# A change to a kernel

A Trainium2 kernel in raw Bass. Each change is traced through the code before it is run; then its result is given, and at the end why.

## The inputs

The reference program's inputs, by name, type and shape:

~~~text
x: float32 [15625, 64]
src: int32 [250000]
dst: int32 [250000]
edge_weight: float32 [250000]
L1_gnn_W_self1: float32 [64, 64]
L1_gnn_W_neigh1: float32 [64, 64]
L1_gnn_b1: float32 [64]
L1_gnn_W_self2: float32 [64, 64]
L1_gnn_W_neigh2: float32 [64, 64]
L1_gnn_b2: float32 [64]
~~~

## The kernel

This version passes the check below. Parts that the changes do not touch are left out, as marked.

~~~python
from contextlib import ExitStack
import numpy as np
import concourse.bass as bass
from concourse import mybir
F32 = mybir.dt.float32
I32 = mybir.dt.int32
U16 = mybir.dt.uint16
BF16 = mybir.dt.bfloat16
ALU = mybir.AluOpType
ACT = mybir.ActivationFunctionType
AX = mybir.AxisListType
P = 128
N, D, E = 15625, 64, 250000
LIGHT, SAGE = 3, 2
LAYERS = LIGHT + SAGE
EPS = 1e-5
SB = 2
BN = SB * P
NB = -(-N // BN)
G = NB * SB
WHOLE = N // P
NPAD = G * P
ROWS = -(-E // P)
FULL = E // P
LAST = E - FULL * P
CH = 16
EXTRAS, HEAD = 64, 128
ITEMS = ROWS + EXTRAS
CHUNKS = ITEMS // CH
TAIL = ITEMS - CHUNKS * CH
SETS = -(-ITEMS // P)
SLOTS = SETS * P
RING = 128
RCH = RING // CH
IDX = 4
HOTS = 8
LOOKAHEAD = 4
BANKS = 4
LOADS = 4
COUNT_P, COUNT_F = 125, E // 125
COUNTS = EXTRAS + 2
DVE_COUNTS = 40
EXTRAS_AT = 6
BUFS = 4
NOWHERE = 1 << 20
DB = 4
STEPS = G // DB
Q = 4
LEAD = 6
PART = [0, 48, 88, 112, G]
# ... lines 51 to 53 left out
XNODES = 3
TOTAL = 2
def used(q):
    return sum(CH if c < CHUNKS else TAIL for c in range(q, CHUNKS + 1, RCH)) * 16
def build_program(nc, x, src, dst, edge_weight, w_self1, w_neigh1, b1, w_self2, w_neigh2, b2, out):
    table = [x] + [nc.dram_tensor(f"table{l}", (NPAD, D), F32, kind="Internal").ap() for l in range(1, LAYERS)]
    table_p = [None] + [t.rearrange("(p g) d -> p g d", p=P) for t in table[1:]]
    edges = nc.dram_tensor("edges", (ROWS, 3 * P), I32, kind="Internal").ap()
    edges_a = edges.rearrange("r (a e) -> r a e", a=3)
    by_block = nc.dram_tensor("by_block", (3 * E, 1), I32, kind="Internal").ap()
    by_block_a = by_block.rearrange("(a e) o -> a (e o)", a=3)
    ctx = ExitStack()
    with ctx:
        def sb(name, shape, dt=F32):
            return ctx.enter_context(nc.sbuf_tensor(name, shape, dt))
        def ps(name, shape, dt=F32):
            return ctx.enter_context(nc.psum_tensor(name, shape, dt))
        def sem(name):
            return ctx.enter_context(nc.semaphore(name))
        nodes = sb("nodes", [P, 4, G, D])
        degree = sb("degree", [P, G])
        src_t = sb("src_t", [P, SLOTS], U16)
        edge_t = sb("edge_t", [P, SLOTS, 2])
        item_regs = sb("item_regs", [1, SLOTS], U16)
        index = sb("index", [P, IDX, CH], I32)
# ... lines 79 to 121 left out
        src_x = room[:, at:at + SLOTS // 2].bitcast(U16)
# ... lines 123 to 127 left out
        low, high = low.bitcast(I32), high.bitcast(I32)
        dst_rel = nodes[:, TOTAL, :, :].rearrange("p g d -> p (g d)")[:, 0:SLOTS].rearrange("p (k e) -> p k e", k=SETS)
        extra_f = nodes[0:EXTRAS, TOTAL, :, :].rearrange("p g d -> p (g d)")[:, SLOTS:SLOTS + 5 * P].rearrange("p (a e) -> p a e", a=5)
        next_dst = sb("next_dst", [COUNT_P, 1], I32)
        falls = sb("falls", [P, 2])
        unsorted_i = sb("unsorted_i", [1, 1], I32)
        before = hot[:, 0, 0:P]
        reached = hot[:, 1, 0:NB + 1]
        inside = hot[:, 2, 0:NB]
# ... lines 137 to 150 left out
        dve_chain = sem("dve_chain")
        src_split, src_done, src_T, src_tab = (sem(n) for n in ("src_split", "src_done", "src_T", "src_tab"))
        falls_set, falls_sum, order_known, next_in = (sem(n) for n in ("falls_set", "falls_sum", "order_known", "next_in"))
        before_set, sort_chain, sort_count, edge_in, inside_set, ranked, placed, row_sorted, resorted = (
# ... lines 155 to 164 left out
        cleared = sem("cleared")
        layer_in = sem("layer_in")
        idx_ready = sem("idx_ready")
        landed = [sem(f"landed{q}") for q in range(RCH)]
        cols_in = sem("cols_in")
        hot_ready = sem("hot_ready")
        items_done = sem("items_done")
        bank_free = sem("bank_free")
        deg_added, summed = sem("deg_added"), sem("summed")
        paced = sem("paced")
        centred, squared, var_set, std_set, normed = (sem(n) for n in ("centred", "squared", "var_set", "std_set", "normed"))
        own_ready, self_turned, self_copied, self_done, self_out = (
# ... lines 177 to 182 left out
        def steps(eng, body):
            with eng.Fori(0, STEPS // 2) as two:
                body(two * 2, 0)
                body(two * 2 + 1, 1)
            body(STEPS - 1, 0)
        def if_unsorted(eng):
            eng.wait_ge(order_known, 1)
            return eng.If(eng.value_load(unsorted_i[0:1, 0:1], min_val=0, max_val=E) > 0)
        def each_row(eng, body):
            with eng.Fori(0, FULL) as r:
                body(r, P)
            body(FULL, LAST)
        @block.sync
        def _(sp):
            sp.dma_start(dst_i, dst.rearrange("(p f) -> p f", p=COUNT_P)).then_inc(dst_in, 16)
            sp.dma_start(next_dst[0:COUNT_P - 1, :], dst.rearrange("(p f) -> p f", p=COUNT_P)[1:COUNT_P, 0:1],
                         allow_slow_non_contiguous=True).then_inc(next_in, 16)
            def load_rows(a, list_, signal):
                head = min(HEAD, P)
                sp.dma_start(rows[:, a, 0, :], list_[0:head * P].rearrange("(p e) -> p e", e=P)).then_inc(signal, 16)
                sp.dma_start(rows[EXTRAS:P, a, 1, :], list_[HEAD * P:(HEAD + P - EXTRAS) * P].rearrange("(p e) -> p e", e=P)).then_inc(signal, 16)
                r0, r1 = 2 * P - EXTRAS, (SETS - 1) * P - EXTRAS
                sp.dma_start(rows[:, a, 2:SETS - 1, :], list_[r0 * P:r1 * P].rearrange("(k p e) -> p k e", p=P, e=P)).then_inc(signal, 16)
                sp.dma_start(rows[0:FULL - r1, a, SETS - 1, :], list_[r1 * P:FULL * P].rearrange("(r e) -> r e", e=P)).then_inc(signal, 16)
                sp.dma_start(rows[FULL - r1:FULL - r1 + 1, a, SETS - 1, 0:LAST],
                             list_[FULL * P:E].rearrange("(r e) -> r e", r=1)).then_inc(signal, 16)
            lists = (src, dst, edge_weight.bitcast(I32))
# ... lines 210 to 218 left out
            sp.dma_start(edges_a[FULL:ROWS, :, :], tail).then_inc(edges_out, 16)
            with if_unsorted(sp):
                def load(r, n):
                    for a, arr in enumerate((src, dst, edge_weight.bitcast(I32))):
                        sp.wait_ge(row_sorted, r + 1)
                        at = bass.ds(r * P, n)
                        sp.dma_start(edge_e[0:n, a:a + 1], arr[at].rearrange("(p o) -> p o", o=1)).then_inc(edge_in, 16)
                each_row(sp, load)
# ... lines 227 to 233 left out
                sp.wait_ge(resorted, 16 * 21)
            sp.wait_ge(src_T, 2 * SETS // 4)
            sp.wait_ge(pads_set, 7)
            sp.dma_start(nodes[:, XNODES, 0:WHOLE, :], x[0:WHOLE * P, :].rearrange("(g p) d -> p g d", p=P)).then_inc(x_in, 16)
# ... lines 238 to 245 left out
            for l in range(LAYERS):
                for q in range(Q):
                    if l == LIGHT - 1:
                        sp.wait_ge(normed, q + 1)
                        sp.dma_start(table_p[LIGHT][:, PART[q]:PART[q + 1], :],
                                     nodes[:, TOTAL, PART[q]:PART[q + 1], :]).then_inc(layer_in, 16)
                    if l == LIGHT:
                        sp.wait_ge(hidden_ready, PART[q + 1] // DB)
                        sp.dma_start(table_p[LIGHT + 1][:, PART[q]:PART[q + 1], :],
                                     nodes[:, XNODES, PART[q]:PART[q + 1], :]).then_inc(layer_in, 16)
                    if l == LIGHT + 1:
                        sp.wait_ge(normed, Q + q + 1)
                        g0, g1 = PART[q], min(PART[q + 1], WHOLE)
                        sp.dma_start(out[g0 * P:g1 * P, :].rearrange("(g p) d -> p g d", p=P),
                                     nodes[:, TOTAL, g0:g1, :]).then_inc(out_done, 16)
            sp.dma_start(out[WHOLE * P:N, :], nodes[0:N - WHOLE * P, TOTAL, WHOLE, :]).then_inc(out_done, 16)
            sp.wait_ge(out_done, 16 * (Q + 1))
            sp.wait_ge(layer_in, 16 * Q * (LAYERS - 1))
        @block.gpsimd
        def _(pool):
            for a, fill in enumerate((0, NOWHERE, 0)):
                pool.memset(rows[0:EXTRAS, a, 1, :], 0).then_inc(pads_set, 1)
                pool.memset(rows[:, a, SETS - 1, :], fill).then_inc(pads_set, 1)
            for a, fill in enumerate((0, NOWHERE, 0)):
                pool.memset(tail[:, a, :], fill).then_inc(tail_set, 1)
            pool.memset(nodes[:, XNODES, WHOLE:G, :], 0.0).then_inc(pads_set, 1)
            pool.iota(iota_i, [[1, BN]], base=0, channel_multiplier=0).then_inc(iota_set, 1)
            pool.memset(ident[:, :], 0.0).then_inc(ident_set, 1)
            pool.wait_ge(ident_set, 1)
            pool.affine_select(out=ident[:, :], in_=ident[:, :], compare_op=ALU.not_equal, fill=1.0, base=0,
                               pattern=[[-1, P]], channel_multiplier=1).then_inc(ident_set, 1)
            pool.iota(block_i[:, :], [[BN, NB]], base=0, channel_multiplier=0).then_inc(item_set, 1)
            pool.iota(lane_i[:, :], [[1, 1]], base=1, channel_multiplier=1).then_inc(item_set, 1)
            with if_unsorted(pool):
                pool.memset(before, 0.0).then_inc(before_set, 1)
                pool.wait_ge(before_set, 1)
                pool.affine_select(out=before, in_=before, compare_op=ALU.is_ge, fill=1.0, base=0,
                                   pattern=[[-1, P]], channel_multiplier=1).then_inc(before_set, 1)
                pool.sem_inc(row_sorted, 1)
                def scatter(r, n):
                    pool.wait_ge(placed, r + 1)
                    pool.sem_inc(paced, 1)
                    for a in range(3):
                        pool.indirect_dma_start(by_block, bass.IndirectOffsetOnAxis(place_i[0:n, a:a + 1], axis=0),
                                                edge_e[0:n, a:a + 1], None).then_inc(scattered[a], 16)
                    for a in range(3):
                        pool.wait_ge(scattered[a], r * 16 + 16)
                    pool.sem_inc(row_sorted, 1)
                each_row(pool, scatter)
                pool.wait_ge(resorted, 16 * 21)
            def gather_chunk(layer, c, q, first=False, n=CH):
                pool.wait_ge(idx_ready, c + (layer * (CHUNKS + 1) + 1))
                if not first:
                    pool.wait_ge(items_done, c * CH + (layer * ITEMS + CH - RING + HOTS))
                    pool.sem_inc(paced, 1)
                for j in range(n):
                    pool.indirect_dma_start(msg[:, q * CH + j, 0:D], None, table[layer],
                                            bass.IndirectOffsetOnAxis(index[:, q % IDX, j:j + 1], axis=0)
                                            ).then_inc(landed[q], 16)
            for l in range(LAYERS):
                if l:
                    pool.wait_ge(layer_in, l * Q * 16)
                for q in range(RCH):
                    if l == 0 and q == EXTRAS_AT:
                        pool.wait_ge(edges_out, 64)
                        pool.wait_ge(extra_known, 1)
                        pool.sem_inc(paced, 1)
                        pool.indirect_dma_start(extra, None, edges, bass.IndirectOffsetOnAxis(extra_row[:, :], axis=0)).then_inc(extra_in, 16)
                    gather_chunk(l, q, q, first=True)
                with pool.Fori(1, CHUNKS // RCH) as turn:
                    for q in range(RCH):
                        gather_chunk(l, turn * RCH + q, q)
                for c in range(CHUNKS // RCH * RCH, CHUNKS):
                    gather_chunk(l, c, c % RCH)
                gather_chunk(l, CHUNKS, CHUNKS % RCH, n=TAIL)
                if l >= LIGHT:
                    half = l - LIGHT
                    if half == 0:
                        pool.wait_ge(degrees_known, 1)
                    pool.wait_ge(bank_free, (l + 1) * ITEMS + BANKS)
                    def means(n, h):
                        pool.wait_ge(mean_turned, n + (half * STEPS + 1))
                        gs = bass.ds(n * DB, DB)
                        pool.tensor_tensor(mean[:, h, :].rearrange("p (g d) -> p g d", g=DB), nodes[:, half, gs, :],
                                           rdeg[:, gs].unsqueeze(2).to_broadcast([P, DB, D]), ALU.mult).then_inc(mean_ready, 1)
                    steps(pool, means)
        @block.tensor
        def _(pe):
            pe.wait_ge(falls_set, 1)
            nc.tensor.matmul(stage[2][:, 0:2], ones[:, :], falls[:, :], start=True, stop=True).then_inc(falls_sum, 1)
            with if_unsorted(pe):
                pe.wait_ge(sort_count, 1)
                nc.tensor.matmul(stage[0][:, 0:NB + 1], ones[:, :], count[:, 0:NB + 1], start=True, stop=True).then_inc(ranked, 1)
                pe.wait_ge(before_set, 2)
                def rank_edges(r, n):
                    pe.wait_ge(inside_set, r + 1)
                    nc.tensor.matmul(stage[0][0:n, 0:NB], before[0:n, 0:n], inside[0:n, :], start=True, stop=True)
                    nc.tensor.matmul(stage[1][:, 0:NB], ones[0:n, :], inside[0:n, :], start=True, stop=True).then_inc(ranked, 1)
                each_row(pe, rank_edges)
            pe.wait_ge(ident_set, 2)
            for four in range(2 * SETS // 4):
                if four % (SETS // 4) == 0:
                    pe.wait_ge(src_done, 1 + four // (SETS // 4))
                rows_f = src_f if four < SETS // 4 else high.bitcast(F32)
                if four >= 2:
                    pe.wait_ge(src_tab, four - 1)
                for k in range(4):
                    c = (four % (SETS // 4) * 4 + k) * P
                    tr = nc.tensor.transpose(stage[four % 2][:, k * P:(k + 1) * P], rows_f[:, c:c + P], ident[:, :])
                tr.then_inc(src_T, 1)
            for two in range(SETS // 2):
                pe.wait_ge(rel_done, 1)
                if two >= BANKS:
# ... lines 359 to 363 left out
            pe.wait_ge(regs_ready, 1)
            nc.tensor.transpose(stage[2][0:SETS, 0:P], regs_f[:, :], ident[:, :]).then_inc(regs_T, 1)
            pe.wait_ge(counted, 2)
            nc.tensor.matmul(stage[0][0:1, 0:NB + 1], ones[:, 0:1], count[:, 0:NB + 1], start=True, stop=True)
            nc.tensor.matmul(stage[0][0:EXTRAS, P:P + 1], count[:, 1:EXTRAS + 1], ones[:, 0:1], start=True, stop=True).then_inc(edge_sum, 1)
            pe.wait_ge(extra_done, 1)
            for a in range(4):
                tr = nc.tensor.transpose(stage[1][:, a * EXTRAS:(a + 1) * EXTRAS],
                                         extra[:, 2 * P:3 * P].bitcast(F32) if a == 3 else extra_f[:, a, :], ident[0:EXTRAS, 0:EXTRAS])
            tr.then_inc(extra_T, 1)
            def sum_chunk(layer, width, c, q, n=CH):
                i = c * CH + layer * ITEMS
                if n == CH:
                    pe.wait_ge(landed[q], (c - q) * (16 * CH // RCH) + (layer * used(q) + 16 * CH))
                else:
                    pe.wait_ge(landed[q], layer * used(q) + used(q))
                for j in range(n):
                    if j % 2 == 0:
                        pe.wait_ge(bank_free, i + (j + 2))
                        pe.wait_ge(hot_ready, i + (j + 2))
                    for g in range(SB):
                        mm = nc.tensor.matmul(sums[j % BANKS][:, g * width:(g + 1) * width],
                                              hot[:, j % HOTS, g * P:(g + 1) * P],
                                              msg[:, q * CH + j, 0:width], start=True, stop=True)
                    mm.then_inc(items_done, 1)
            def sum_layer(layer, width):
                with pe.Fori(0, CHUNKS // RCH) as turn:
                    for q in range(RCH):
                        sum_chunk(layer, width, turn * RCH + q, q)
                for c in range(CHUNKS // RCH * RCH, CHUNKS):
                    sum_chunk(layer, width, c, c % RCH)
                sum_chunk(layer, width, CHUNKS, CHUNKS % RCH, n=TAIL)
            def turn_self(l, n):
                pe.wait_ge(own_ready, n + (l * STEPS + 1))
                for two in range(DB // 2):
                    tr = nc.tensor.transpose(stage[0][:, two * P:(two + 1) * P], own[:, two * P:(two + 1) * P], ident[:, :])
                tr.then_inc(self_turned, 1)
            def product_self(l, n):
                pe.wait_ge(self_copied, n + (l * STEPS + 1))
                pe.wait_ge(self_out, n + (l * STEPS + 1))
                nc.tensor.matmul(stage[2][:, 0:DB * D], ones[0:1, :], bias[:, l, :, :].rearrange("p g d -> p (g d)"),
                                 start=True, stop=False)
                if l == 1:
                    nc.tensor.matmul(stage[2][:, 0:DB * D], ident[:, :],
                                     nodes[:, TOTAL, bass.ds(n * DB, DB), :].rearrange("p g d -> p (g d)"),
                                     start=False, stop=False)
                for two in range(DB // 2):
                    mm = nc.tensor.matmul(stage[2][:, two * P:(two + 1) * P], turned[:, 0, two * P:(two + 1) * P],
                                          weights[:, l, 0, :], start=False, stop=two == DB // 2 - 1)
                mm.then_inc(self_done, 1)
            def sage_layer(l, width):
                layer = LIGHT + l
                def step(n, q):
                    for k in range(4):
                        sum_chunk(layer, width, n * 4 + k, q + k)
                    product_self(l, n)
                turn_self(l, 0)
                with pe.Fori(0, STEPS // 2) as two:
                    step(two * 2, 0)
                    turn_self(l, two * 2 + 1)
                    step(two * 2 + 1, 4)
                    turn_self(l, two * 2 + 2)
                step(STEPS - 1, (STEPS - 1) % 2 * 4)
                for c in (CHUNKS - 2, CHUNKS - 1):
                    sum_chunk(layer, width, c, c % RCH)
                sum_chunk(layer, width, CHUNKS, CHUNKS % RCH, n=TAIL)
            def dense(l):
                def turn_over(n, h):
                    t = n + l * STEPS
                    pe.wait_ge(mean_ready, t + 1)
                    pe.wait_ge(mean_copied, t + 1)
                    for two in range(DB // 2):
                        tr = nc.tensor.transpose(stage[h][:, two * P:(two + 1) * P], mean[:, h, two * P:(two + 1) * P], ident[:, :])
                    tr.then_inc(mean_turned, 1)
                def product(n, h):
                    t = n + l * STEPS
                    pe.wait_ge(mean_copied, t + 3)
                    pe.wait_ge(dense_out, t + 1)
                    for two in range(DB // 2):
                        mm = nc.tensor.matmul(sums[h][:, two * P:(two + 1) * P], turned[:, h, two * P:(two + 1) * P],
                                              weights[:, l, 1, :], start=True, stop=True)
                    mm.then_inc(dense_done, 1)
                turn_over(0, 0)
                with pe.Fori(0, STEPS // 2) as two:
                    turn_over(two * 2 + 1, 1)
                    product(two * 2, 0)
                    turn_over(two * 2 + 2, 0)
                    product(two * 2 + 1, 1)
                product(STEPS - 1, 0)
            with pe.Fori(0, LIGHT) as l:
                sum_layer(l, D)
            pe.wait_ge(par_in, 16 * 2 * (4 + DB))
            pe.wait_ge(normed, Q)
            sage_layer(0, D + 1)
            dense(0)
            pe.wait_ge(hidden_ready, STEPS)
            sage_layer(1, D)
            dense(1)
        @block.scalar
        def _(act):
            def node_row(n):
                return nodes[:, n, :, :].rearrange("p g d -> p (g d)")
            def clear(n):
                nc.scalar.activation(node_row(n), zero[:, 0:1].to_broadcast([P, G * D]), ACT.Copy).then_inc(cleared, 1)
            def src_columns(n):
                to = (src_x if n < SETS // 4 else src_t[:, :])
                c = n % (SETS // 4) * 512
                act.wait_ge(src_T, n + 1)
                nc.scalar.activation(to[:, c:c + 512], stage[n % 2][:, :], ACT.Copy).then_inc(src_tab, 1)
            def index_chunk(layer, c, q, first=False):
                if not first:
                    before = (q - IDX) % RCH
                    act.wait_ge(landed[before], (c - IDX - before) * (16 * CH // RCH) + (layer * used(before) + 16 * CH))
                nc.scalar.activation(index[:, q % IDX, :], (src_t[:, :] if layer else src_x)[:, bass.ds(c * CH, CH)],
                                     ACT.Copy).then_inc(idx_ready, 1)
            def index_chunks(layer):
                with act.Fori(1, CHUNKS // RCH) as turn:
                    for q in range(RCH):
                        index_chunk(layer, turn * RCH + q, q)
                for c in range(CHUNKS // RCH * RCH, CHUNKS + 1):
                    index_chunk(layer, c, c % RCH)
            src_columns(0)
            act.wait_ge(src_tab, 1)
            for c in range(IDX):
                index_chunk(0, c, c, first=True)
            for n in range(1, 2 * SETS // 4):
                src_columns(n)
            for two in range(SETS // 2):
                act.wait_ge(rel_T, two + 1)
                nc.scalar.activation(edge_t[:, two * 2 * P:(two + 1) * 2 * P, :].rearrange("p (k c) a -> p k a c", k=2),
                                     sums[two % BANKS][:, :].rearrange("p (k a c) -> p k a c", k=2, a=2), ACT.Copy).then_inc(tab_done, 1)
            act.wait_ge(regs_T, 1)
            nc.scalar.activation(regs_i, stage[2][0:SETS, 0:P], ACT.Copy).then_inc(regs_copied, 1)
            act.wait_ge(regs_copied, 1)
            act.dma_start(item_regs[0:1, :].rearrange("r (k p) -> r k p", k=SETS), regs_i).then_inc(regs_in, 16)
            act.wait_ge(starts_set, 2)
            for b in range(DVE_COUNTS, NB):
                c = IDX + (b - DVE_COUNTS) // 8
                if b > DVE_COUNTS and (b - DVE_COUNTS) % 8 == 0 and c - 1 < RCH:
                    index_chunk(0, c - 1, c - 1)
                if b > DVE_COUNTS:
                    act.wait_ge(signed, b - DVE_COUNTS)
                nc.scalar.activation(signs, dst_f, ACT.Sign, bias=starts[0:COUNT_P, b:b + 1], scale=-1.0,
                                     accum_out=below_act[0:COUNT_P, b:b + 1]).then_inc(signed, 1)
            for c in range(IDX + (NB - 1 - DVE_COUNTS) // 8, RCH):
                index_chunk(0, c, c)
            act.wait_ge(extra_T, 1)
            got = stage[1][:, 0:4 * EXTRAS].rearrange("p (a c) -> p a c", a=4)
            at = slice(HEAD, HEAD + EXTRAS)
            nc.scalar.activation(src_x[:, at], got[:, 0, :], ACT.Copy).then_inc(src_tab, 1)
            nc.scalar.activation(src_t[:, at], got[:, 1, :], ACT.Copy).then_inc(src_tab, 1)
            nc.scalar.activation(edge_t[:, at, :].rearrange("p c a -> p a c"), got[:, 2:4, :], ACT.Copy).then_inc(tab_done, 1)
            clear(0)
            act.wait_ge(x_in, 32)
            nc.scalar.activation(node_row(TOTAL), node_row(XNODES), ACT.Copy, scale=float(LIGHT + 2)).then_inc(total_set, 1)
            act.wait_ge(src_tab, 2 * SETS // 4 + 2)
            def norm(n, squares, scale):
                for q in range(Q):
                    gs = slice(PART[q], PART[q + 1])
                    act.wait_ge(centred, n * Q + q + 1)
                    nc.scalar.activation(nodes[:, squares, gs, :], nodes[:, TOTAL, gs, :], ACT.Square).then_inc(squared, 1)
                for q in range(Q):
                    gs = slice(PART[q], PART[q + 1])
                    act.wait_ge(var_set, n * Q + q + 1)
                    nc.scalar.activation(rstd[:, gs], rstd[:, gs], ACT.Sqrt, scale=scale).then_inc(std_set, 1)
            def take_own(l, n):
                if not isinstance(n, int) or n:
                    act.wait_ge(self_turned, n + l * STEPS)
                nc.scalar.activation(own[:, :].rearrange("p (g d) -> p g d", g=DB),
                                     nodes[:, XNODES if l else TOTAL, bass.ds(n * DB, DB), :], ACT.Copy).then_inc(own_ready, 1)
            def copy_self(l, n):
                act.wait_ge(self_turned, n + (l * STEPS + 1))
                nc.scalar.activation(turned[:, 0, 0:DB // 2 * P], stage[0][:, 0:DB // 2 * P], ACT.Copy).then_inc(self_copied, 1)
            def keep_self(l, n):
                act.wait_ge(self_done, n + (l * STEPS + 1))
                nc.scalar.activation(nodes[:, XNODES, bass.ds(n * DB, DB), :],
                                     stage[2][:, 0:DB * D].rearrange("p (g d) -> p g d", g=DB), ACT.Copy).then_inc(self_out, 1)
            def sage_chunks(l):
                layer = LIGHT + l
                take_own(l, 0)
                copy_self(l, 0)
                take_own(l, 1)
                for c in range(IDX, LEAD + 1):
                    index_chunk(layer, c, c)
                def around(n, q):
                    keep_self(l, n)
                    copy_self(l, n + 1)
                    for k in range(4):
                        index_chunk(layer, n * 4 + (LEAD + 1 + k), (q + LEAD + 1 + k) % RCH)
                with act.Fori(0, (STEPS - 3) // 2) as two:
                    around(two * 2, 0)
                    take_own(l, two * 2 + 2)
                    around(two * 2 + 1, 4)
                    take_own(l, two * 2 + 3)
                around(STEPS - 3, 0)
                take_own(l, STEPS - 1)
                around(STEPS - 2, 4)
                keep_self(l, STEPS - 1)
            def dense(l):
                def columns(n, h):
                    act.wait_ge(mean_turned, n + (l * STEPS + 3))
                    nc.scalar.activation(turned[:, h, 0:DB // 2 * P], stage[h][:, 0:DB // 2 * P], ACT.Copy).then_inc(mean_copied, 1)
                def result(n, h):
                    if l == 0:
                        act.wait_ge(dense_out, n + 3)
                        gs = bass.ds(n * DB, DB)
                        nc.scalar.activation(nodes[:, XNODES, gs, :], nodes[:, XNODES, gs, :], ACT.Relu).then_inc(hidden_ready, 1)
                columns(0, 0)
                with act.Fori(0, STEPS // 2) as two:
                    columns(two * 2 + 1, 1)
                    result(two * 2, 0)
                    columns(two * 2 + 2, 0)
                    result(two * 2 + 1, 1)
                result(STEPS - 1, 0)
            for l in range(LAYERS):
                if l:
                    for c in range(IDX):
                        act.wait_ge(landed[(CHUNKS - 2 + c) % RCH], l * used((CHUNKS - 2 + c) % RCH))
                        index_chunk(l, c, c, first=True)
                if l == LIGHT + 1:
                    act.wait_ge(layer_in, (LAYERS - 1) * Q * 16)
                if l == LIGHT:
                    act.wait_ge(normed, Q)
                if l and l < LIGHT:
                    for c in range(IDX, RCH):
                        index_chunk(l, c, c)
                if l < LIGHT:
                    index_chunks(l)
                else:
                    sage_chunks(l - LIGHT)
                if l == 0:
                    act.wait_ge(bounds_known, 1)
                    act.wait_ge(idx_ready, CHUNKS + 1)
                    clear(1)
                if l in (1, 2):
                    act.wait_ge(summed, l)
                    clear(l - 1)
                if l < LIGHT - 1:
                    for q in range(Q):
                        if q < Q - 1:
                            upto = act.value_load(done_by_i[0:1, PART[q + 1] // SB:PART[q + 1] // SB + 1], min_val=0, max_val=ITEMS)
                            act.wait_ge(bank_free, upto + (l * ITEMS + BANKS))
                        else:
                            act.wait_ge(bank_free, (l + 1) * ITEMS + BANKS)
                        act.dma_start(table_p[l + 1][:, PART[q]:PART[q + 1], :],
                                      nodes[:, l, PART[q]:PART[q + 1], :]).then_inc(layer_in, 16)
                if l == LIGHT - 1:
                    norm(0, XNODES, float((LIGHT + 1) ** 2))
                if l == LIGHT:
                    dense(0)
                if l == LIGHT + 1:
                    dense(1)
                    norm(1, 0, 1.0)
        @block.vector
        def _(dve):
            chained = [0]
            def link(ins):
                chained[0] += 1
                ins.then_inc(dve_chain, 1)
                dve.wait_ge(dve_chain, chained[0])
            nc.vector.memset(ones[:, :], 1.0)
            nc.vector.memset(weights[:, :, :, :], 0.0).then_inc(weights_clear, 1)
            nc.vector.memset(zero[:, :], 0.0)
            nc.vector.memset(degree[:, :], 0.0)
            nc.vector.memset(msg[:, :, D:D + 1], 1.0)
            link(nc.vector.memset(count[:, :], 0.0))
            link(nc.vector.memset(count[0:COUNT_P, NB:NB + 1], float(COUNT_F)))
            dve.sem_inc(items_done, HOTS)
            dve.sem_inc(bank_free, BANKS)
            dve.sem_inc(self_out, 1)
            for ready in (mean_turned, mean_copied, dense_out):
                dve.sem_inc(ready, 2)
            link(nc.vector.memset(falls[:, :], 0.0))
            dve.wait_ge(dst_in, 16)
            link(nc.vector.tensor_copy(dst_f, dst_i))
            dve.sem_inc(starts_set, 1)
            link(nc.vector.tensor_tensor(below[:, 0:COUNT_F - 1], dst_f[:, 0:COUNT_F - 1], dst_f[:, 1:COUNT_F], ALU.is_gt))
            link(nc.vector.tensor_reduce(falls[0:COUNT_P, 0:1], below[:, 0:COUNT_F - 1], AX.X, ALU.max))
# ... lines 642 to 645 left out
            link(nc.vector.tensor_scalar(starts[:, :], block_i[:, :], -0.5, None, ALU.add))
            dve.sem_inc(starts_set, 1)
            dve.wait_ge(falls_sum, 1)
            link(nc.vector.tensor_reduce(sum_f[:, 0:1], stage[2][:, 0:2], AX.X, ALU.add))
            nc.vector.tensor_copy(unsorted_i[:, :], sum_f[0:1, 0:1]).then_inc(order_known, 1)
            with if_unsorted(dve):
                sorted_ = [0]
                def step(ins, base=None):
                    sorted_[0] += 1
                    ins.then_inc(sort_chain, 1)
                    dve.wait_ge(sort_chain, sorted_[0] if base is None else base + sorted_[0])
                with dve.Fori(1, NB) as b:
                    nc.vector.tensor_scalar(below, dst_f, starts[0:COUNT_P, bass.ds(b, 1)], None, ALU.is_lt, ALU.add,
                                            accum_out=count[0:COUNT_P, bass.ds(b, 1)]).then_inc(sort_chain, 1)
                    dve.wait_ge(sort_chain, b)
                sorted_[0] = NB - 1
                dve.sem_inc(sort_count, 1)
                dve.wait_ge(ranked, 1)
                step(nc.vector.tensor_copy(filled_to, stage[0][:, 0:NB]))
# ... lines 665 to 668 left out
                def place_edges(r, n):
# ... lines 670 to 683 left out
                    step(nc.vector.tensor_copy(place_i[0:n, :], rank[0:n, 0:3]), base)
                    dve.sem_inc(placed, 1)
                    assert sorted_[0] == per_row
                each_row(dve, place_edges)
# ... lines 688 to 695 left out
            link(nc.vector.tensor_scalar(first_dst[:, :], block_of[:, :], float(BN), None, ALU.mult))
            nc.vector.tensor_tensor(dst_rel, rows[:, 1, :, :], first_dst[:, :].unsqueeze(2).to_broadcast([P, SETS, P]),
                                    ALU.subtract).then_inc(rel_done, 1)
            dve.wait_ge(item_set, 2)
            link(nc.vector.tensor_scalar(regs_f[:, :], block_of[:, :], float(NB - 1), float(SB), ALU.min, ALU.mult))
            nc.vector.tensor_scalar(regs_f[0:EXTRAS, 1:2], lane_i[:, :], float(NB - 1), float(SB), ALU.min, ALU.mult).then_inc(regs_ready, 1)
            link(nc.vector.tensor_scalar(lane_first[:, :], lane_i[:, :], float(BN), None, ALU.mult))
            for b in range(1, DVE_COUNTS):
                link(nc.vector.tensor_scalar(below, dst_f, float(BN * b), None, ALU.is_lt, ALU.add,
                                             accum_out=count[0:COUNT_P, b:b + 1]))
            dve.sem_inc(counted, 1)
            dve.wait_ge(iota_set, 1)
            nc.vector.tensor_copy(iota_p[:, :], iota_i)
            dve.wait_ge(signed, NB - DVE_COUNTS)
            nc.vector.tensor_scalar(count[0:COUNT_P, DVE_COUNTS:NB], below_act[0:COUNT_P, DVE_COUNTS:NB], 0.5, COUNT_F / 2,
                                    ALU.mult, ALU.add).then_inc(counted, 1)
            dve.wait_ge(edge_sum, 1)
            link(nc.vector.tensor_copy(extra_at[:, :], stage[0][0:EXTRAS, P:P + 1]))
            link(nc.vector.tensor_scalar(extra_row[:, :], extra_at[:, :], 7, None, ALU.arith_shift_right))
            dve.sem_inc(extra_known, 1)
            link(nc.vector.tensor_scalar(extra_rem[:, :], extra_at[:, :], P - 1, None, ALU.bitwise_and))
            link(nc.vector.tensor_scalar(extra_first[:, :], extra_rem[:, :], 0.0, -float(NOWHERE), ALU.is_equal, ALU.mult))
# ... lines 718 to 730 left out
            link(nc.vector.tensor_scalar(extra_f[:, 2, :], extra[:, P:2 * P], extra_first[:, :], None, ALU.subtract))
            dve.sem_inc(extra_done, 1)
            dve.wait_ge(tab_done, SETS // 2 + 1)
            dve.wait_ge(regs_in, 16)
            dve.wait_ge(total_set, 1)
            def columns(layer, chunk, h):
                nc.vector.tensor_copy(edge_c[:, h, :, :], edge_t[:, bass.ds(chunk * CH, CH), :]).then_inc(cols_in, 1)
                dve.wait_ge(cols_in, chunk + (layer * (CHUNKS + 1) + 1))
            def one_hot(j):
                c = edge_c[:, j // CH % 2, j % CH, :]
                nc.vector.tensor_scalar(hot[:, j % HOTS, :], iota_p[:, :], c[:, 0:1], c[:, 1:2],
                                        ALU.is_equal, ALU.mult).then_inc(hot_ready, 1)
            def add_layer(layer, to, degrees):
                width = D + 1 if degrees else D
                def load(c, k):
                    return nc.values_load_multi_w_load_instructions(
                        item_regs[0:1, bass.ds(c * CH + k * LOADS, LOADS)], engines=[mybir.EngineType.DVE],
                        min_val=0, max_val=G - SB,
                        skip_runtime_bounds_check_because="a block's first group is below G by construction")[1]
                def add(i, j, group):
                    if j % 2 == 0:
                        dve.wait_ge(items_done, i + (HOTS + j + 2))
                    dve.wait_ge(bank_free, i + (BANKS + j))
                    got = sums[j % BANKS][:, 0:SB * width].rearrange("p (g d) -> p g d", g=SB)
                    if degrees:
                        d = degree[:, bass.ds(group, SB)]
                        nc.vector.tensor_tensor(d, d, got[:, :, D], ALU.add).then_inc(deg_added, 1)
                    s = (nodes[:, to, bass.ds(group, SB), :] if isinstance(to, int) else
                         nodes[:, bass.ds(to, 1), bass.ds(group, SB), :].rearrange("p l g d -> p (l g) d"))
                    nc.vector.tensor_tensor(s, s, got[:, :, 0:D], ALU.add).then_inc(bank_free, 1)
                def body(turn, last):
                    i = turn * (2 * CH) + layer * ITEMS
                    for j in range(2 * CH):
                        if j % LOADS == 0:
                            groups = load(turn * 2 + j // CH, j % CH // LOADS)
                        ahead = j + LOOKAHEAD
                        if ahead < (2 * CH + TAIL if last else 3 * CH):
# ... lines 768 to 783 left out
            with dve.Fori(0, LIGHT - 1) as l:
                dve.wait_ge(cleared, l + 1)
                add_layer(l, l, False)
                nc.vector.tensor_tensor(nodes[:, TOTAL, :, :], nodes[:, TOTAL, :, :],
                                        nodes[:, bass.ds(l, 1), :, :].rearrange("p l g d -> p (l g) d"), ALU.add).then_inc(summed, 1)
                dve.wait_ge(summed, l + 1)
            add_layer(LIGHT - 1, TOTAL, False)
            def totals(l, first, last):
                def total(n, h):
                    dve.wait_ge(dense_done, n + (l * STEPS + 1))
                    gs = bass.ds(n * DB, DB)
                    nc.vector.tensor_tensor(nodes[:, TOTAL if l else XNODES, gs, :], nodes[:, XNODES, gs, :],
                                            sums[h][:, 0:DB * D].rearrange("p (g d) -> p g d", g=DB), ALU.add).then_inc(dense_out, 1)
                with dve.Fori(first // 2, last // 2) as two:
                    total(two * 2, 0)
                    total(two * 2 + 1, 1)
                if last % 2:
                    total(last - 1, 0)
            def norm(n):
                def wide(v, q):
                    return v.unsqueeze(2).to_broadcast([P, PART[q + 1] - PART[q], D])
# ... lines 805 to 838 left out
ARGS = ["x", "src", "dst", "edge_weight", "L1_gnn_W_self1", "L1_gnn_W_neigh1", "L1_gnn_b1",
        "L1_gnn_W_self2", "L1_gnn_W_neigh2", "L1_gnn_b2"]
def kernel(**inputs):
# ... lines 842 to 845 left out
    for name in ARGS:
        a = np.ascontiguousarray(inputs[name])
        arrays[f"in_{name}"] = a
        args.append(nc.dram_tensor(f"in_{name}", a.shape, mybir.dt.from_np(a.dtype), kind="ExternalInput").ap())
    args.append(nc.dram_tensor("out", (N, D), F32, kind="ExternalOutput").ap())
# ... lines 851 to 854 left out
~~~

## The check

Each version is built for the chip and then run in the instruction-level simulator with its race detector on. The run must end, and the outputs must be finite and agree with the reference within bounds. A version can fail by a data race, a semaphore race, a deadlock, NaN or inf, wrong values, a read of memory that it has not written, or a refusal by the build. The simulator fills memory that was never written with NaN and refuses most reads of bytes that still belong to an earlier tile. The race detector takes semaphore waits and drains, with what follows from them, as order. Queue order serves between TensorE's matmuls and transposes, except in the row-tile case below; on another engine it does not order a compute instruction's write after an earlier compute instruction's read, whatever the distance. It also counts as data races, when nothing orders them, two engines on one PSUM bank and 32-partition quadrant, reads included; two matmuls from different row tiles of one tiling mode into one bank and quadrant; and two Pool instructions in which different Q7 cores both read or both write the same 16 partitions, the cores being counted from each operand's start partition. A wait on an engine's compute instruction covers its earlier compute instructions. Most reads of SBUF or PSUM bytes last written under another tensor's name are refused, padding included.

## Change 1, to the kernel above

~~~diff
--- before.py
+++ after.py
@@ -293,11 +293,19 @@
                     pool.sem_inc(row_sorted, 1)
                 each_row(pool, scatter)
                 pool.wait_ge(resorted, 16 * 21)
+            def index_chunk(layer, c, q):
+                nc.gpsimd.tensor_copy(index[:, q % IDX, :], (src_t[:, :] if layer else src_x)[:, bass.ds(c * CH, CH)]
+                                      ).then_inc(idx_ready, 1)
             def gather_chunk(layer, c, q, first=False, n=CH):
                 pool.wait_ge(idx_ready, c + (layer * (CHUNKS + 1) + 1))
                 if not first:
                     pool.wait_ge(items_done, c * CH + (layer * ITEMS + CH - RING + HOTS))
                     pool.sem_inc(paced, 1)
+                if n == CH and not (first and q < IDX - 1):
+                    before = (q + 1 - IDX) % RCH
+                    pool.wait_ge(landed[before], (c + 1 - IDX - before) * (16 * CH // RCH) + (layer * used(before) + 16 * CH))
+                if n == CH:
+                    index_chunk(layer, c + 1, q + 1)
                 for j in range(n):
                     pool.indirect_dma_start(msg[:, q * CH + j, 0:D], None, table[layer],
                                             bass.IndirectOffsetOnAxis(index[:, q % IDX, j:j + 1], axis=0)
@@ -305,12 +313,17 @@
             for l in range(LAYERS):
                 if l:
                     pool.wait_ge(layer_in, l * Q * 16)
+                else:
+                    pool.wait_ge(src_tab, 1)
+                index_chunk(l, 0, 0)
                 for q in range(RCH):
                     if l == 0 and q == EXTRAS_AT:
                         pool.wait_ge(edges_out, 64)
                         pool.wait_ge(extra_known, 1)
                         pool.sem_inc(paced, 1)
                         pool.indirect_dma_start(extra, None, edges, bass.IndirectOffsetOnAxis(extra_row[:, :], axis=0)).then_inc(extra_in, 16)
+                    if l == 0 and q == RCH - 1:
+                        pool.wait_ge(src_tab, 2 * SETS // 4 + 2)
                     gather_chunk(l, q, q, first=True)
                 with pool.Fori(1, CHUNKS // RCH) as turn:
                     for q in range(RCH):
@@ -470,23 +483,7 @@
                 c = n % (SETS // 4) * 512
                 act.wait_ge(src_T, n + 1)
                 nc.scalar.activation(to[:, c:c + 512], stage[n % 2][:, :], ACT.Copy).then_inc(src_tab, 1)
-            def index_chunk(layer, c, q, first=False):
-                if not first:
-                    before = (q - IDX) % RCH
-                    act.wait_ge(landed[before], (c - IDX - before) * (16 * CH // RCH) + (layer * used(before) + 16 * CH))
-                nc.scalar.activation(index[:, q % IDX, :], (src_t[:, :] if layer else src_x)[:, bass.ds(c * CH, CH)],
-                                     ACT.Copy).then_inc(idx_ready, 1)
-            def index_chunks(layer):
-                with act.Fori(1, CHUNKS // RCH) as turn:
-                    for q in range(RCH):
-                        index_chunk(layer, turn * RCH + q, q)
-                for c in range(CHUNKS // RCH * RCH, CHUNKS + 1):
-                    index_chunk(layer, c, c % RCH)
-            src_columns(0)
-            act.wait_ge(src_tab, 1)
-            for c in range(IDX):
-                index_chunk(0, c, c, first=True)
-            for n in range(1, 2 * SETS // 4):
+            for n in range(2 * SETS // 4):
                 src_columns(n)
             for two in range(SETS // 2):
                 act.wait_ge(rel_T, two + 1)
@@ -498,15 +495,10 @@
             act.dma_start(item_regs[0:1, :].rearrange("r (k p) -> r k p", k=SETS), regs_i).then_inc(regs_in, 16)
             act.wait_ge(starts_set, 2)
             for b in range(DVE_COUNTS, NB):
-                c = IDX + (b - DVE_COUNTS) // 8
-                if b > DVE_COUNTS and (b - DVE_COUNTS) % 8 == 0 and c - 1 < RCH:
-                    index_chunk(0, c - 1, c - 1)
                 if b > DVE_COUNTS:
                     act.wait_ge(signed, b - DVE_COUNTS)
                 nc.scalar.activation(signs, dst_f, ACT.Sign, bias=starts[0:COUNT_P, b:b + 1], scale=-1.0,
                                      accum_out=below_act[0:COUNT_P, b:b + 1]).then_inc(signed, 1)
-            for c in range(IDX + (NB - 1 - DVE_COUNTS) // 8, RCH):
-                index_chunk(0, c, c)
             act.wait_ge(extra_T, 1)
             got = stage[1][:, 0:4 * EXTRAS].rearrange("p (a c) -> p a c", a=4)
             at = slice(HEAD, HEAD + EXTRAS)
@@ -539,25 +531,20 @@
                 nc.scalar.activation(nodes[:, XNODES, bass.ds(n * DB, DB), :],
                                      stage[2][:, 0:DB * D].rearrange("p (g d) -> p g d", g=DB), ACT.Copy).then_inc(self_out, 1)
             def sage_chunks(l):
-                layer = LIGHT + l
                 take_own(l, 0)
                 copy_self(l, 0)
                 take_own(l, 1)
-                for c in range(IDX, LEAD + 1):
-                    index_chunk(layer, c, c)
-                def around(n, q):
+                def around(n):
                     keep_self(l, n)
                     copy_self(l, n + 1)
-                    for k in range(4):
-                        index_chunk(layer, n * 4 + (LEAD + 1 + k), (q + LEAD + 1 + k) % RCH)
                 with act.Fori(0, (STEPS - 3) // 2) as two:
-                    around(two * 2, 0)
+                    around(two * 2)
                     take_own(l, two * 2 + 2)
-                    around(two * 2 + 1, 4)
+                    around(two * 2 + 1)
                     take_own(l, two * 2 + 3)
-                around(STEPS - 3, 0)
+                around(STEPS - 3)
                 take_own(l, STEPS - 1)
-                around(STEPS - 2, 4)
+                around(STEPS - 2)
                 keep_self(l, STEPS - 1)
             def dense(l):
                 def columns(n, h):
@@ -576,20 +563,11 @@
                     result(two * 2 + 1, 1)
                 result(STEPS - 1, 0)
             for l in range(LAYERS):
-                if l:
-                    for c in range(IDX):
-                        act.wait_ge(landed[(CHUNKS - 2 + c) % RCH], l * used((CHUNKS - 2 + c) % RCH))
-                        index_chunk(l, c, c, first=True)
                 if l == LIGHT + 1:
                     act.wait_ge(layer_in, (LAYERS - 1) * Q * 16)
                 if l == LIGHT:
                     act.wait_ge(normed, Q)
-                if l and l < LIGHT:
-                    for c in range(IDX, RCH):
-                        index_chunk(l, c, c)
-                if l < LIGHT:
-                    index_chunks(l)
-                else:
+                if l >= LIGHT:
                     sage_chunks(l - LIGHT)
                 if l == 0:
                     act.wait_ge(bounds_known, 1)
~~~

### Trace

1. Hunks in diff order.
 - Pool section: adds `index_chunk` as `nc.gpsimd.tensor_copy` into `index[:, q % IDX, :]`, incrementing `idx_ready`. `gather_chunk` gains a wait on `landed[before]` and writes chunk c+1.
 - Pool layer loop: adds a wait on `src_tab` 1, `index_chunk(l, 0, 0)`, and a wait on `src_tab` 10 before q = 7.
 - Scalar prologue: its `index_chunk` and `index_chunks` go, and `src_columns` runs n = 0..7 plainly.
 - Scalar counting loop: the interleaved index chunks go.
 - `sage_chunks`: the index chunks go, with their `landed` waits.
 - Scalar layer loop: the first four chunks with `landed` waits go, as do the chunks of layers 0, 1 and 2.

2. Constants: NB = 62, G = 124, STEPS = 31, ITEMS = 1954 + 64 = 2018, CHUNKS = 126, TAIL = 2, SETS = 16, SLOTS = 2048, RCH = 8, IDX = 4. Count of `idx_ready` per layer: one from `index_chunk(l, 0, 0)`, then c+1 for c = 0..125, making 127 = CHUNKS + 1. `gather_chunk` waits for `c + layer*127 + 1`, which is chunk c's own copy. Only Pool increments it, in sequence. The count holds.

3. Is an index slot overwritten while a gather still reads it? Chunk c+1 takes slot (c+1) % 4, last used by chunk c-3.
 - First trip, q = 3, c = 3: before = 0, value 0*32 + 256, chunk 0 landed.
 - Turn 1, q = 0, c = 8: before = 5, (9-4-5)*32 + 256 = 256, chunk 5 landed.
 - c = 120: before = 5, 112*32 + 256 = 3840 = 15*256, and chunks 5..117 are 15 chunks.
 - c = 125, q = 5: before = 2, (126-4-2)*32 + 256 = 4096, chunks 2..122, 16 chunks.
 The next chunk on the same ring position is not yet issued at any of these waits, so no other increment can fill the count. This closes.

4. At a layer change, slots 0..3 were last used by chunks 124, 125, 126 and 123, and q < 3 carries no `landed` wait. Pool first does `pool.wait_ge(layer_in, l * Q * 16)`. For l = 1 and 2 the fourth table DMA was issued after `act.wait_ge(bank_free, (l + 1) * ITEMS + BANKS)` of the preceding layer, hence after every matmul and every landed gather. For l = 3 the DMAs follow `normed`, after the full accumulation. For l = 4 Pool itself waited for all of `bank_free` before its means. Slot reuse is ordered.

5. Are the copy's sources written? Chunk 0 reads columns 0..15 of `src_x`, written by `src_columns(0)`, covered by `src_tab` 1. Chunks 1..7 stay below column 128. Chunk 8 starts at column 128, where the extras go, and is written inside `gather_chunk` at q = 7, after `src_tab` reaches 8 + 2 = 10. That also covers all of `src_t`. The last chunk reads columns 2016..2031 of 2048.

6. Could the `src_tab` 10 wait lock up? It needs `extra_T`, which needs `extra_done`, and that chain starts with the gather of `extra`, issued at EXTRAS_AT = 6, before q = 7. Its index and edge inputs do not depend on chunk 7. No cycle shows; the DVE lines between are partly left out.

7. Legality of the copy: both operands are SBUF, starting at partition 0, so cores match. The Trainium skill on GPSIMD lists `tensor_copy` and forbids only PSUM. Node ids stay below 15872, exact in fp32 as the values pass from uint16 to int32. The wait on `idx_ready` before the DMA orders the Pool write with the DMA read.

8. `src_x` lies in `room`, whose placement is left out. The scalar engine still does `act.wait_ge(idx_ready, CHUNKS + 1)` before `clear(1)`, and this now means all 127 Pool copies of layer 0 have finished. If `room` lies under nodes 1, that use closes.

9. Which orders did the removed scalar waits supply besides slot reuse? In layer 0 the scalar queue issues four DMAs reading `nodes[:, 0, PART[q]:PART[q + 1], :]`, incrementing `layer_in`. Then comes l = 1, where `clear(0)` writes all of `nodes[:, 0]`.
 Before: `index_chunk(1, 4, 4)` waited on `landed[0]` ≥ used(0) + 256, i.e. chunk 0 of layer 1. Pool issues those gathers only after `layer_in` ≥ 64, so the scalar engine knew by implication that all four table DMAs had completed before `clear(0)`.

10. After: at l = 1 neither `if l == LIGHT + 1`, `if l == LIGHT` nor `if l >= LIGHT` applies. The instructions up to the clear are `act.wait_ge(summed, l)` with value 1 and `clear(l - 1)`. Does `summed` ≥ 1 imply `layer_in` ≥ 64? DVE increments it on the TOTAL addition directly after `add_layer(0, ...)`. That accumulation consumes layer 0 items, gathered from `x`, with no `layer_in` wait needed. The middle of `add_layer` is left out, but the visible chain from layer 0 gathers gives no such order. `summed` shows that DVE has read nodes 0, not that the DMAs have.

11. Does issue from the same scalar queue help? No: the Trainium skill's DMA page says that the completion semaphore at its full count is the ordering a kernel author has; the issuing engine goes on after the issue. The fourth DMA is issued once `bank_free` reaches 2022, and the next scalar wait concerns only DVE. So the DMA's read of nodes 0 and the activation's write of zeros to the same bytes have nothing between them. It could also put zeros into `table1`, though the missing order exists whatever the timing.

12. The same at l = 2: the DMAs of l = 1 read `nodes[:, 1]`, then `summed` ≥ 2 and `clear(1)`. Layer 2 gathers, whose landing formerly proved `layer_in` ≥ 128, are no longer waited for. The same gap appears a second time.

13. Remaining places. At l = 4, `act.wait_ge(layer_in, (LAYERS - 1) * Q * 16)` still stands before `keep_self` rewrites XNODES. At l = 3, `take_own` reads TOTAL after `normed`, and the table DMA also only reads it. The prologue's `clear(0)` follows `extra_T`, which comes after the Pool gather at q = 6, so dropping the waits on chunks 0..3 loses little there.

14. Weighing: the moved index path itself is counted correctly and does not stall. The removed scalar waits carried the only visible order between the table-store DMAs and the clears of their source buffers. The first gap is met at the end of layer 0, on every schedule as missing order, ahead of any comparison of outputs. The forecast is a data race on `nodes[:, 0]` between the DMA to table 1 and `clear(0)`.

Verdict before the run: it fails with a data race (chance of passing: 5 in 100).

### Result

The version failed with a data race.

~~~text
RaceCondition: Single-core race (core 0)
WRITE(nodes) without proper synchronization with prior op READ(nodes) that updates layer_in to 16, but this WRITE only waited on layer_in >= 0. The prior op is SDMA packets on HWDGE queue of Activation (qActDynamicHW) engines 0,1,2,3,4,5,6,7,8,9,10,11,12,13,14,15 (#1 on engine 0).
Prior Instruction I-9936 : ACT DMACopy wait:S[bank_free]>=R[Activation_tmp_9933] out=[dt.float32@table1_set:[[7936, 128], [1, 3072]]] in=[dt.float32@nodes_set:[[31744, 128], [1, 3072]]] queue=qActDynamicHW mode=Copy oob_is_err=True cce_op=AluOpType.bypass single_packet=False ant_dge_precooked=True  update:S[layer_in]+=16
Current Instruction I-9966 : ACT Activation wait:S[summed]>=1 out=[dt.float32@nodes_set:[[31744, 128], [1, 7936]]] in=[dt.float32@zero_set:[[1, 128], [0, 7936]], 0, 1, 0] func=ActivationFunctionType.Copy  update:S[cleared]++1
~~~

## Trying a fix

Steps 9 to 11 found this fault, and step 12 its second place: I-9936 is the first table store reading `nodes`, I-9966 is `clear(0)` behind `summed` >= 1, with `layer_in` waited only to 0. Both clears need the full count, `l * Q * 16`.

~~~diff
--- before.py
+++ after.py
@@ -576,4 +576,5 @@
                 if l in (1, 2):
                     act.wait_ge(summed, l)
+                    act.wait_ge(layer_in, l * Q * 16)
                     clear(l - 1)
                 if l < LIGHT - 1:
~~~

The wait is for 64 before `clear(0)` and 128 before `clear(1)`, exactly the stores issued by then, so it cannot lock up. Later `layer_in` increments come after it: the scalar engine's own stores, then sync's behind `normed`, which needs this engine's squares. Index copies stay on Pool. The sage layers keep their own handshakes. The remaining risk is an order in a left-out line that the removed `landed` waits also supplied. Chance of passing: 88 in 100.

The patched version passed the check.

The run confirms that one wait, run at both clears, closes the reported pair and that no further race, deadlock or wrong value follows in the check; the patched version was not run on a chip. No run tested the count of 128 at `clear(1)` alone. The patch cures the fault. It excludes only the overlap of a clear with the stores that read the part of `nodes` it overwrites, an overlap that the kernel before the change did not have either, and the index copies stay on Pool. The printed code shows no other place to mend.

## Why change 1 failed

The rule: before a compute engine overwrites the source of a DMA, it needs a wait or a drain, its own or through a chain, from which that DMA's completion follows. It rests on the Trainium skill's DMA page, which names the completion semaphore at its full count as the author's ordering. Before the change the clears were protected at one remove, by the scalar engine's `landed` waits on gathers that Pool issued after its own `layer_in` wait. On a chip the order is equally missing, and zeros could reach the table; this was not run.

The trace in hindsight. Steps 9 to 11 decided it, and they hold. Recounted: 3840 = 15 × 256 at c = 120, 4096 = 16 × 256 at c = 125, 127 index copies per layer, `src_tab` 10, `bank_free` 2022.

Step 11 argued from the fourth store; the message names the first, and one missing wait leaves all four open. Step 10 rested partly on left-out lines of `add_layer`; "only waited on layer_in >= 0" settles that doubt. The second gap, step 12 at `clear(1)`, is not shown by the message, and the patched version closes it with 128. Step 8, on where `room` lies, and step 6, on left-out DVE lines, rested on unprinted code; the patched version keeps both arrangements and ran to its end without a race or a deadlock.

To carry over. When work and its waits move from one engine to another, list for each removed wait every order it implied at one remove, and check that before the old engine's later overwrite of a DMA's source there is still a wait or a drain, its own or through a chain, from which that DMA's completion follows.
